# A change to a kernel

A Trainium2 kernel in raw Bass. Each change is traced through the code before it is run; then its result is given, and at the end why.

## The inputs

From the reference program:

~~~python
kernel_name = 'mk_gnn_resnorm_d1_gnn_r64_8cc6f9'
~~~

The reference program's inputs, by name, type and shape:

~~~text
x: float32 [100000, 128]
src: int32 [50000]
dst: int32 [50000]
edge_attr_20: float32 [50000, 20]
edge_weight: float32 [50000]
L0_gnn_W_in2f: float32 [128, 128]
L0_gnn_W_f1: float32 [20, 128]
L0_gnn_b_f1: float32 [128]
L0_gnn_W_f2: float32 [128, 128]
L0_gnn_b_f2: float32 [128]
L0_gnn_W_o1: float32 [128, 128]
L0_gnn_b_o1: float32 [128]
L0_gnn_W_o2: float32 [128, 128]
L0_gnn_b_o2: float32 [128]
~~~

## The kernel

This version passes the check below.

~~~python
import concourse.bass as bass
from concourse import mybir
from contextlib import ExitStack
def gnn_resnorm_kernel(nc, x, dstT, src, srcT, attrT, weightT, W_in2f, W_f1, b_f1, W_f2, b_f2,
                       W_o1, b_o1, W_o2, b_o2, out):
    f32, bf16, i32 = mybir.dt.float32, mybir.dt.bfloat16, mybir.dt.int32
    ALU = mybir.AluOpType
    ACT = mybir.ActivationFunctionType
    N, F = x.shape
    R, E = attrT.shape
    TE, NTILES = dstT.shape
    T = 4
    GE = T * TE
    NG = E // GE
    U = 4
    V = 6
    VS = 3
    NI = NG // U
    LEAD = 9
    NM = NI - LEAD
    assert NI * U == NG and NG * GE == E and NTILES * TE == E and F == 128
    MIX = ((0, (0, 1)), (1, (2,)), (2, (3, 4)), (3, (5,)))
    RING = (LEAD + 1) * U
    assert V % VS == 0 and V % 2 == 0 and 0 <= NG - NM * V <= U
    DUMP = GE
    CN = 12
    Q = CN // 4
    NCH = N // (128 * CN)
    NPP = NCH * CN
    ND = 128 * NPP
    TP, TN = 80, 2
    assert ND + TP * TN == N
    NS = 4
    KN = NCH // NS
    assert NCH == KN * NS + 1
    LOG2 = 0.6931471805599453
    EPS = 1e-5
    assert N + DUMP < (1 << 24)
    agg_dram = nc.dram_tensor("agg_dram", [N + DUMP, F], f32, kind="Internal").ap()
    ZN = 12
    NZ = (N + DUMP) // (128 * ZN)
    ZREST = N + DUMP - NZ * 128 * ZN
    assert ZREST % ZN == 0 and ZREST // ZN <= 128
    def chunked(a):
        return a[0:ND, :].rearrange("(p c) f -> p (c f)", c=NPP)
    def rest(a):
        return a[ND:N, :].rearrange("(p c) f -> p (c f)", c=TN)
    x_ch, agg_ch, out_ch = chunked(x), chunked(agg_dram), chunked(out)
    def wait(engine, semaphore, count):
        if not isinstance(count, int) or count > 0:
            engine.wait_ge(semaphore, count)
    def after(i, j):
        return (i, j + 1) if j + 1 < U else (i + 1, 0)
    ctx = ExitStack()
    with ctx:
        def sb(name, shape, dt=f32):
            return ctx.enter_context(nc.sbuf_tensor(name, shape, dt))
        def sem(name):
            return ctx.enter_context(nc.semaphore(name))
        w_in = sb("w_in", [F, F])
        w_f1 = sb("w_f1", [R, F])
        w_f2 = sb("w_f2", [F, F])
        w_o1 = sb("w_o1", [F, F])
        w_o2 = sb("w_o2", [F, F])
        bf1_col = sb("bf1_col", [F, 1])
        bo1_col = sb("bo1_col", [F, 1])
        b_rows = sb("b_rows", [1, 2, F])
        c_rows = sb("c_rows", [1, 2, F])
        c_parts = sb("c_parts", [1, 2, 3, F], bf16)
        c3 = sb("c3", [3, 2, T, F], bf16)
        ones3 = sb("ones3", [3, 128], bf16)
        neg_bf1, neg_bo1 = sb("neg_bf1", [F, 1]), sb("neg_bo1", [F, 1])
        left_f1, left_o1 = sb("left_f1", [F, 1]), sb("left_o1", [F, 1])
        ident = sb("ident", [128, 128])
        zeros = sb("zeros", [128, ZN * F])
        weight = sb("weight", [TE, NTILES])
        src_col = sb("src_col", [TE, NTILES], i32)
        src_f = sb("src_f", [TE, NTILES])
        dump_i = sb("dump_i", [TE, T], i32)
        dump = sb("dump", [TE, T])
        not_after = sb("not_after", [TE, GE])
        dst_idx = [sb(f"dst_idx{j}", [TE, T], i32) for j in range(U)]
        attr = [sb(f"attr{j}", [R, GE]) for j in range(U)]
        xg = [sb(f"xg{j}", [TE, T, F]) for j in range(U)]
        e1 = sb("e1", [F, GE])
        s1 = [sb(f"s1_{k}", [F, GE]) for k in range(2)]
        xt = [sb(f"xt{k}", [F, GE]) for k in range(2)]
        h = sb("h", [TE, T, F])
        msg = sb("msg", [128, RING * T * F])
        src_row = [sb(f"src_row{v}", [128, GE], i32) for v in range(VS)]
        SAME_AT = [TE * t * (t + 1) // 2 for t in range(T + 1)]
        same = [sb(f"same{k}", [TE, SAME_AT[T]]) for k in range(2)]
        rank = [sb(f"rank{k}", [TE, T]) for k in range(2)]
        dumped = sb("dumped", [TE, T])
        agg_idx = [sb(f"agg_idx{v}", [TE, T], i32) for v in range(VS)]
        sums = [sb(f"sums{v}", [TE, T, F]) for v in range(VS)]
        xn = [sb(f"xn{s}", [128, CN, F]) for s in range(NS)]
        an, rows_out = ([msg[:, n * CN * F:(n + 1) * CN * F].rearrange("p (c f) -> p c f", c=CN)
                         for n in range(a, a + NS)] for a in (0, NS))
        at = [sb(f"at{k}", [F, 512]) for k in range(2)]
        s2 = [sb(f"s2_{k}", [F, 512]) for k in range(2)]
        e2 = [sb(f"e2_{k}", [F, 512]) for k in range(2)]
        stats = sb("stats", [128, CN, 6])
        dmean = sb("dmean", [128, CN])
        msum = [sb(f"msum{k}", [128, CN]) for k in range(2)]
        m2 = sb("m2", [128, CN])
        var = [sb(f"var{k}", [128, CN]) for k in range(2)]
        rstd0 = [sb(f"rstd0_{k}", [128, CN]) for k in range(2)]
        newton = sb("newton", [128, CN])
        rstd = [sb(f"rstd{k}", [128, CN]) for k in range(2)]
        nmr = [sb(f"nmr{k}", [128, CN]) for k in range(2)]
        bank = [ctx.enter_context(nc.psum_tensor(f"bank{n}", [128, 512], f32)) for n in range(8)]
        z1_ps, xt_ps, h_ps, w_ps, sum_ps = bank[0:5]
        c_ps = bank[7]
        at_ps, z2_ps, y_ps = bank[0:2], bank[2:4], bank[4:6]
        weights_in = sem("weights_in")
        edges_in = sem("edges_in")
        c3_in = sem("c3_in")
        dst_in = [sem(f"dst_in{j}") for j in range(U)]
        src_in = [sem(f"src_in{v}") for v in range(VS)]
        attr_in = [sem(f"attr_in{j}") for j in range(U)]
        xg_in = [sem(f"xg_in{j}") for j in range(U)]
        zeroed = sem("zeroed")
        added = sem("added")
        xn_in = [sem(f"xn_in{s}") for s in range(NS)]
        an_in = [sem(f"an_in{s}") for s in range(NS)]
        out_done = [sem(f"out_done{s}") for s in range(NS)]
        zeros_set = sem("zeros_set")
        pool_consts = sem("pool_consts")
        dve_consts = sem("dve_consts")
        left_ready = sem("left_ready")
        split_step = sem("split_step")
        c_parts_ready = sem("c_parts_ready")
        gather_turns = sem("gather_turns")
        add_turns = sem("add_turns")
        z1_ready = sem("z1_ready")
        abs1_ready = sem("abs1_ready")
        e1_ready = sem("e1_ready")
        l1_ready = sem("l1_ready")
        s1_ready = sem("s1_ready")
        xtp_ready = sem("xtp_ready")
        xt_ready = sem("xt_ready")
        hp_ready = sem("hp_ready")
        h_ready = sem("h_ready")
        w_ready = sem("w_ready")
        msg_ready = sem("msg_ready")
        same_ready = sem("same_ready")
        dumped_ready = sem("dumped_ready")
        agg_idx_ready = sem("agg_idx_ready")
        sump_ready = sem("sump_ready")
        sums_ready = sem("sums_ready")
        atp_ready = sem("atp_ready")
        at_ready = sem("at_ready")
        z2_ready = sem("z2_ready")
        abs2_ready = sem("abs2_ready")
        e2_ready = sem("e2_ready")
        l2_ready = sem("l2_ready")
        s2_ready = sem("s2_ready")
        y_ready = sem("y_ready")
        xy_ready = sem("xy_ready")
        stat_step = sem("stat_step")
        var_ready = sem("var_ready")
        lnvar_ready = sem("lnvar_ready")
        rough_ready = sem("rough_ready")
        norm_step = sem("norm_step")
        rstd_ready = sem("rstd_ready")
        norm_ready = sem("norm_ready")
        rows_ready = sem("rows_ready")
        normalise_turns = sem("normalise_turns")
        N_WEIGHTS = 9
        def batch(k, s, q, back):
            n = Q * s + q - back
            turns = n // (Q * NS)
            n -= turns * Q * NS
            return NS * (k + turns) + n // Q, n // Q, n % Q, Q * NS * (k + turns) + n
        def b_slot(s, q):
            return (Q * s + q) % 2
        def real(*at_batch):
            return not isinstance(at_batch[3], int) or at_batch[3] >= 0
        def node_loop(engine, step):
            for s in range(NS):
                for q in range(Q):
                    step(0, s, q)
            with engine.Fori(1, KN) as k:
                for s in range(NS):
                    for q in range(Q):
                        step(k, s, q)
            for q in range(Q):
                step(KN, 0, q)
        LAST = (KN, 0, Q - 1)
        REST = Q * NCH
        RS, RB = 1, REST % 2
        block = ctx.enter_context(nc.Block())
        @block.sync
        def _(sp):
            for j in range(U):
                sp.dma_start(dst_idx[j][:, :], dstT[:, j * T:(j + 1) * T]).then_inc(dst_in[j], 16)
                sp.dma_start(attr[j][:, :], attrT[:, j * GE:(j + 1) * GE]).then_inc(attr_in[j], 16)
            for t, a in ((w_f1, W_f1), (w_in, W_in2f), (w_f2, W_f2), (w_o1, W_o1), (w_o2, W_o2)):
                sp.dma_start(t[:, :], a).then_inc(weights_in, 16)
            sp.dma_start(bf1_col[:, :], b_f1.rearrange("(p a) -> p a", a=1)).then_inc(weights_in, 16)
            sp.dma_start(bo1_col[:, :], b_o1.rearrange("(p a) -> p a", a=1)).then_inc(weights_in, 16)
            sp.dma_start(b_rows[:, 0, :], b_f2.rearrange("(a n) -> a n", a=1)).then_inc(weights_in, 16)
            sp.dma_start(b_rows[:, 1, :], b_o2.rearrange("(a n) -> a n", a=1)).then_inc(weights_in, 16)
            sp.dma_start(weight[:, :], weightT).then_inc(edges_in, 16)
            sp.dma_start(src_col[:, :], srcT).then_inc(edges_in, 16)
            for v in range(VS):
                sp.dma_start(src_row[v][:, :], src[v * GE:(v + 1) * GE].partition_broadcast(128)).then_inc(src_in[v], 16)
            sp.wait_ge(c_parts_ready, 1)
            for k in range(2):
                for t in range(T):
                    sp.dma_start(c3[:, k, t, :], c_parts[0:1, k, :, :]).then_inc(c3_in, 16)
            def next_front(i, j):
                sp.wait_ge(xg_in[j], 16 * T * (i + 1))
                sp.dma_start(dst_idx[j][:, :], dstT[:, bass.ds((i + 1) * U * T + j * T, T)]).then_inc(dst_in[j], 16)
                sp.wait_ge(z1_ready, U * i + j + 1)
                sp.dma_start(attr[j][:, :], attrT[:, bass.ds((i + 1) * U * GE + j * GE, GE)]).then_inc(attr_in[j], 16)
            def next_back(s, b):
                m = V * s + b
                sp.wait_ge(same_ready, m + 1)
                sp.dma_start(src_row[b % VS][:, :],
                             src[bass.ds((m + VS) * GE, GE)].partition_broadcast(128)).then_inc(src_in[b % VS], 16)
            zero_ch = agg_dram[0:NZ * 128 * ZN, :].rearrange("(p c) f -> p (c f)", p=128)
            sp.wait_ge(zeros_set, 1)
            sp.dma_start(agg_dram[NZ * 128 * ZN:N + DUMP, :].rearrange("(p c) f -> p (c f)", c=ZN),
                         zeros[0:ZREST // ZN, :]).then_inc(zeroed, 16)
            def zero(n):
                sp.dma_start(zero_ch[:, bass.ds(n * ZN * F, ZN * F)], zeros[:, :]).then_inc(zeroed, 16)
            for n in range(NZ % LEAD):
                zero(n)
            with sp.Fori(0, LEAD) as i:
                for j in range(U):
                    for n in range(j * (NZ // LEAD) // U, (j + 1) * (NZ // LEAD) // U):
                        zero(i * (NZ // LEAD) + NZ % LEAD + n)
                    next_front(i, j)
            with sp.Fori(0, NM - 1) as s:
                for j, backs in MIX:
                    next_front(LEAD + s, j)
                    for b in backs:
                        next_back(s, b)
            for b in range(NG - V * (NM - 1) - VS):
                next_back(NM - 1, b)
            def load_x(c, s):
                sp.dma_start(xn[s][:, :, :].rearrange("p c f -> p (c f)"),
                             x_ch[:, bass.ds(c * CN * F, CN * F)]).then_inc(xn_in[s], 16)
            def load_agg(c, s):
                sp.dma_start(an[s][:, :, :].rearrange("p c f -> p (c f)"),
                             agg_ch[:, bass.ds(c * CN * F, CN * F)]).then_inc(an_in[s], 16)
            def store(c, s):
                sp.dma_start(out_ch[:, bass.ds(c * CN * F, CN * F)],
                             rows_out[s][:, :, :].rearrange("p c f -> p (c f)")).then_inc(out_done[s], 16)
            def step(c, s):
                if not isinstance(c, int) or c >= 2:
                    sp.wait_ge(rows_ready, c - 1)
                    store(c - 2, (s - 2) % NS)
                    if not isinstance(c, int) or c + 2 < NCH:
                        load_x(c + 2, (s + 2) % NS)
                sp.wait_ge(atp_ready, Q * (c + 1))
                if not isinstance(c, int) or c + 4 < NCH:
                    load_agg(c + 4, s)
            for s in range(NS):
                load_x(s, s)
            sp.wait_ge(added, 16 * NTILES)
            for s in range(NS):
                load_agg(s, s)
            for s in range(NS):
                step(s, s)
            with sp.Fori(1, KN - 1) as k:
                for s in range(NS):
                    step(NS * k + s, s)
            for s in range(NS):
                step(NS * (KN - 1) + s, s)
                if s == RS:
                    sp.dma_start(an[RS][0:TP, 0:TN, :].rearrange("p c f -> p (c f)"), rest(agg_dram)).then_inc(an_in[RS], 16)
            step(NCH - 1, 0)
            sp.dma_start(xn[RS][0:TP, 0:TN, :].rearrange("p c f -> p (c f)"), rest(x)).then_inc(xn_in[RS], 16)
            sp.wait_ge(rows_ready, NCH - 1)
            store(NCH - 2, (NCH - 2) % NS)
            sp.wait_ge(rows_ready, NCH)
            store(NCH - 1, 0)
            sp.wait_ge(rows_ready, NCH + 1)
            sp.dma_start(rest(out), rows_out[RS][0:TP, 0:TN, :].rearrange("p c f -> p (c f)")).then_inc(out_done[RS], 16)
            for s in range(NS):
                sp.wait_ge(out_done[s], 16 * (KN + (s in (0, RS))))
        @block.gpsimd
        def _(pool):
            def gather(i, j, tiles):
                for t in tiles:
                    pool.indirect_dma_start(
                        out=xg[j][:, t, :], out_offset=None, in_=x,
                        in_offset=bass.IndirectOffsetOnAxis(ap=dst_idx[j][:, t:t + 1], axis=0),
                    ).then_inc(xg_in[j], 16)
            def ready_to_gather(i, j):
                pool.wait_ge(dst_in[j], 16 * (i + 1))
                wait(pool, xtp_ready, U * (i - 1) + j + 1)
                pool.sem_inc(gather_turns, 1)
            def add(s, b):
                m = V * s + b
                pool.wait_ge(agg_idx_ready, m + 1)
                pool.wait_ge(sums_ready, m + 1)
                wait(pool, added, 16 * T * m)
                pool.sem_inc(add_turns, 1)
                for t in range(T):
                    pool.indirect_dma_start(
                        out=agg_dram, in_=sums[b % VS][:, t, :], in_offset=None,
                        out_offset=bass.IndirectOffsetOnAxis(ap=agg_idx[b % VS][:, t:t + 1], axis=0),
                        compute_op=ALU.add,
                    ).then_inc(added, 16)
            nc.gpsimd.memset(ident[:, :], 0.0).then_inc(pool_consts, 1)
            nc.gpsimd.memset(not_after[:, :], 1.0).then_inc(pool_consts, 1)
            ready_to_gather(0, 0)
            gather(0, 0, range(T))
            pool.wait_ge(pool_consts, 2)
            pool.affine_select(out=ident[:, :], in_=ident[:, :], compare_op=ALU.not_equal, fill=1.0,
                               base=0, pattern=[[-1, 128]], channel_multiplier=1).then_inc(pool_consts, 1)
            pool.affine_select(out=not_after[:, :], in_=not_after[:, :], compare_op=ALU.is_ge, fill=0.0,
                               base=GE - TE, pattern=[[-1, GE]], channel_multiplier=1).then_inc(pool_consts, 1)
            pool.iota(dump_i[:, :], pattern=[[TE, T]], base=N, channel_multiplier=1).then_inc(pool_consts, 1)
            for j in range(1, U):
                ready_to_gather(0, j)
                gather(0, j, range(T))
            with pool.Fori(1, LEAD + 1) as i:
                for j in range(U):
                    ready_to_gather(i, j)
                    gather(i, j, range(T))
            pool.wait_ge(zeroed, 16 * (NZ + 1))
            pool.sem_inc(add_turns, 1)
            def add_and_gather(s):
                for b in range(V):
                    add(s, b)
                    for g in range(b * U * T // V, (b + 1) * U * T // V):
                        if g % T == 0:
                            ready_to_gather(LEAD + s + 1, g // T)
                        gather(LEAD + s + 1, g // T, (g % T,))
            add_and_gather(0)
            with pool.Fori(1, NM - 1) as s:
                add_and_gather(s)
            for b in range(NG - V * (NM - 1)):
                add(NM - 1, b)
            def normalise(c, s, stores, P=128, C=CN):
                wait(pool, out_done[s], 16 * stores)
                pool.wait_ge(norm_ready, c + 1)
                pool.sem_inc(normalise_turns, 1)
                for r in range(C):
                    last = nc.gpsimd.tensor_scalar(rows_out[s][0:P, r, :], xn[s][0:P, r, :], rstd[s % 2][0:P, r:r + 1],
                                                   nmr[s % 2][0:P, r:r + 1], ALU.mult, ALU.add)
                last.then_inc(rows_ready, 1)
            for s in range(NS):
                normalise(s, s, 0)
            with pool.Fori(1, KN) as k:
                for s in range(NS):
                    normalise(NS * k + s, s, k)
            normalise(NCH - 1, 0, KN)
            normalise(NCH, RS, KN, TP, TN)
        @block.tensor
        def _(pe):
            pe.wait_ge(weights_in, 16 * N_WEIGHTS)
            pe.wait_ge(dve_consts, 1)
            nc.tensor.matmul(c_ps[0:1, 0:F], left_f1[:, :], w_f2[:, :], start=True, stop=True)
            nc.tensor.matmul(c_ps[0:1, F:2 * F], left_o1[:, :], w_o2[:, :], start=True, stop=True).then_inc(left_ready, 1)
            pe.wait_ge(pool_consts, 5)
            pe.wait_ge(c3_in, 16 * 2 * T)
            def filter_in(i, j):
                n = U * i + j
                pe.wait_ge(attr_in[j], 16 * (i + 1))
                wait(pe, s1_ready, n)
                nc.tensor.matmul(z1_ps[:, 0:GE], w_f1[:, :], attr[j][:, :], start=True, stop=True).then_inc(z1_ready, 1)
                pe.wait_ge(xg_in[j], 16 * T * (i + 1))
                wait(pe, xt_ready, n)
                for t in range(T):
                    last = nc.tensor.transpose(xt_ps[:, t * TE:(t + 1) * TE], xg[j][:, t, :], ident[0:TE, 0:TE])
                last.then_inc(xtp_ready, 1)
            def message(i, j):
                n = U * i + j
                pe.wait_ge(xt_ready, n + 1)
                wait(pe, h_ready, n)
                for t in range(T):
                    last = nc.tensor.matmul(h_ps[0:TE, t * F:(t + 1) * F], xt[j % 2][:, t * TE:(t + 1) * TE],
                                            w_in[:, :], start=True, stop=True)
                last.then_inc(hp_ready, 1)
                wait(pe, msg_ready, n)
                pe.wait_ge(s1_ready, n + 1)
                nc.tensor.matmul(w_ps[0:TE, :], ones3[:, 0:TE], c3[:, 0, :, :].rearrange("p t f -> p (t f)"),
                                 start=True, stop=False, skip_group_check=True)
                for t in range(T):
                    last = nc.tensor.matmul(w_ps[0:TE, t * F:(t + 1) * F], s1[j % 2][:, t * TE:(t + 1) * TE], w_f2[:, :],
                                            start=False, stop=(t == T - 1), skip_group_check=True)
                last.then_inc(w_ready, 1)
            def sum_group(s, b):
                m = V * s + b
                pe.wait_ge(same_ready, m + 1)
                wait(pe, sums_ready, m)
                for t in range(T):
                    for u in range(t, T):
                        last = nc.tensor.matmul(
                            sum_ps[0:TE, t * F:(t + 1) * F],
                            same[b % 2][:, SAME_AT[u] + t * TE:SAME_AT[u] + (t + 1) * TE],
                            msg[0:TE, bass.ds((m % RING) * (T * F) + u * F, F)], start=(u == t), stop=(u == T - 1))
                last.then_inc(sump_ready, 1)
            filter_in(0, 0)
            for j in range(U):
                filter_in(*after(0, j))
                message(0, j)
            with pe.Fori(1, LEAD) as i:
                for j in range(U):
                    filter_in(*after(i, j))
                    message(i, j)
            def both(s, last=False):
                for j, backs in MIX:
                    if not (last and j == U - 1):
                        filter_in(*after(LEAD + s, j))
                    message(LEAD + s, j)
                    for b in backs:
                        sum_group(s, b)
            both(0)
            with pe.Fori(1, NM - 1) as s:
                both(s)
            both(NM - 1, last=True)
            for b in range(V, NG - V * (NM - 1)):
                sum_group(NM - 1, b)
            pe.wait_ge(sums_ready, NG)
            def transpose_agg(c, s, q, b, k, P=128, tiles=4):
                pe.wait_ge(an_in[s], 16 * (k + 1))
                wait(pe, at_ready, b - 1)
                for t in range(tiles):
                    last = nc.tensor.transpose(at_ps[b_slot(s, q)][:, t * P:(t + 1) * P], an[s][0:P, 4 * q + t, :],
                                               ident[0:P, 0:P])
                last.then_inc(atp_ready, 1)
            def hidden(c, s, q, b, W=512):
                pe.wait_ge(at_ready, b + 1)
                wait(pe, s2_ready, b - 1)
                p = b_slot(s, q)
                nc.tensor.matmul(z2_ps[p][:, 0:W], w_o1[:, :], at[p][:, 0:W], start=True, stop=True).then_inc(z2_ready, 1)
            def update(c, s, q, b, P=128, tiles=4):
                pe.wait_ge(s2_ready, b + 1)
                wait(pe, xy_ready, b - 1)
                p = b_slot(s, q)
                nc.tensor.matmul(y_ps[p][0:P, 0:tiles * F], ones3[:, 0:P], c3[:, 1, 0:tiles, :].rearrange("p t f -> p (t f)"),
                                 start=True, stop=False, skip_group_check=True)
                for t in range(tiles):
                    last = nc.tensor.matmul(y_ps[p][0:P, t * F:(t + 1) * F], s2[p][:, t * P:(t + 1) * P], w_o2[:, :],
                                            start=False, stop=(t == tiles - 1), skip_group_check=True)
                last.then_inc(y_ready, 1)
            def step(k, s, q):
                transpose_agg(*batch(k, s, q, 0), k)
                for stage, back in ((hidden, 1), (update, 3)):
                    if real(*batch(k, s, q, back)):
                        stage(*batch(k, s, q, back))
            node_loop(pe, step)
            the_rest = (NCH, RS, 0, REST)
            transpose_agg(*the_rest, KN, TP, TN)
            hidden(*batch(*LAST, 0))
            update(*batch(*LAST, 2))
            hidden(*the_rest, TP * TN)
            update(*batch(*LAST, 1))
            update(*batch(*LAST, 0))
            update(*the_rest, TP, TN)
        @block.scalar
        def _(act):
            act.preload_act_table_set("natural_log_exp_and_others")
            act.wait_ge(weights_in, 16 * N_WEIGHTS)
            def abs1(i, j):
                n = U * i + j
                act.wait_ge(z1_ready, n + 1)
                wait(act, s1_ready, n)
                nc.scalar.activation(e1[:, :], z1_ps[:, 0:GE], ACT.Abs, bias=bf1_col[:, :]).then_inc(abs1_ready, 1)
            def exp1(i, j):
                act.wait_ge(abs1_ready, U * i + j + 1)
                nc.scalar.activation(e1[:, :], e1[:, :], ACT.Exp, scale=-1.0).then_inc(e1_ready, 1)
            def copy_xt(i, j):
                n = U * i + j
                act.wait_ge(xtp_ready, n + 1)
                wait(act, hp_ready, n - 1)
                nc.scalar.activation(xt[j % 2][:, :], xt_ps[:, 0:GE], ACT.Copy).then_inc(xt_ready, 1)
            def copy_h(i, j):
                n = U * i + j
                act.wait_ge(hp_ready, n + 1)
                wait(act, msg_ready, n)
                nc.scalar.activation(h[:, :, :].rearrange("p t f -> p (t f)"), h_ps[0:TE, :],
                                     ACT.Copy).then_inc(h_ready, 1)
            def ln1(i, j):
                act.wait_ge(e1_ready, U * i + j + 1)
                nc.scalar.activation(e1[:, :], e1[:, :], ACT.Ln, bias=1.0).then_inc(l1_ready, 1)
            def copy_sums(s, b):
                m = V * s + b
                act.wait_ge(sump_ready, m + 1)
                wait(act, added, 16 * T * (m - VS + 1))
                nc.scalar.activation(sums[b % VS][:, :, :].rearrange("p t f -> p (t f)"), sum_ps[0:TE, :],
                                     ACT.Copy).then_inc(sums_ready, 1)
            def front(i, j):
                abs1(*after(i, j))
                exp1(*after(i, j))
                copy_xt(*after(i, j))
                ln1(*after(i, j))
                copy_h(i, j)
            def both(s, last=False):
                for j, backs in MIX:
                    if last and j == U - 1:
                        copy_h(LEAD + s, j)
                    else:
                        front(LEAD + s, j)
                    for b in backs:
                        copy_sums(s, b)
            abs1(0, 0)
            exp1(0, 0)
            copy_xt(0, 0)
            ln1(0, 0)
            for j in range(U):
                front(0, j)
            with act.Fori(1, LEAD) as i:
                for j in range(U):
                    front(i, j)
            both(0)
            with act.Fori(1, NM - 1) as s:
                both(s)
            both(NM - 1, last=True)
            for b in range(V, NG - V * (NM - 1)):
                copy_sums(NM - 1, b)
            def copy_at(c, s, q, b, W=512):
                p = b_slot(s, q)
                act.wait_ge(atp_ready, b + 1)
                wait(act, z2_ready, b - 1)
                nc.scalar.activation(at[p][:, 0:W], at_ps[p][:, 0:W], ACT.Copy).then_inc(at_ready, 1)
            def abs2(c, s, q, b, W=512):
                p = b_slot(s, q)
                act.wait_ge(z2_ready, b + 1)
                wait(act, s2_ready, b - 1)
                nc.scalar.activation(e2[p][:, 0:W], z2_ps[p][:, 0:W], ACT.Abs, bias=bo1_col[:, :]).then_inc(abs2_ready, 1)
            def exp2(c, s, q, b, W=512):
                p = b_slot(s, q)
                act.wait_ge(abs2_ready, b + 1)
                nc.scalar.activation(e2[p][:, 0:W], e2[p][:, 0:W], ACT.Exp, scale=-1.0).then_inc(e2_ready, 1)
            def ln2(c, s, q, b, W=512):
                p = b_slot(s, q)
                act.wait_ge(e2_ready, b + 1)
                nc.scalar.activation(e2[p][:, 0:W], e2[p][:, 0:W], ACT.Ln, bias=1.0).then_inc(l2_ready, 1)
            def rough_rstd(c, s, P=128, C=CN):
                r0 = rstd0[s % 2][0:P, 0:C]
                act.wait_ge(var_ready, c + 1)
                nc.scalar.activation(r0, var[s % 2][0:P, 0:C], ACT.Ln).then_inc(lnvar_ready, 1)
                act.wait_ge(lnvar_ready, c + 1)
                nc.scalar.activation(r0, r0, ACT.Exp, scale=-0.5).then_inc(rough_ready, 1)
            def step(k, s, q):
                for stage, back in ((copy_at, 0), (abs2, 1), (ln2, 2), (exp2, 1)):
                    if real(*batch(k, s, q, back)):
                        stage(*batch(k, s, q, back))
                c, cs, cq, b = batch(k, s, q, 4)
                if cq == Q - 1 and real(c, cs, cq, b):
                    rough_rstd(c, cs)
            node_loop(act, step)
            the_rest = (NCH, RS, 0, REST)
            copy_at(*the_rest, TP * TN)
            abs2(*batch(*LAST, 0))
            ln2(*batch(*LAST, 1))
            exp2(*batch(*LAST, 0))
            rough_rstd(NCH - 2, NS - 1)
            abs2(*the_rest, TP * TN)
            exp2(*the_rest, TP * TN)
            ln2(*batch(*LAST, 0))
            ln2(*the_rest, TP * TN)
            rough_rstd(NCH - 1, 0)
            rough_rstd(NCH, RS, TP, TN)
        @block.vector
        def _(dve):
            nc.vector.memset(zeros[:, :], 0.0).then_inc(zeros_set, 1)
            nc.vector.memset(ones3[:, :], 1.0)
            dve.wait_ge(weights_in, 16 * N_WEIGHTS)
            nc.vector.tensor_scalar(neg_bf1[:, :], bf1_col[:, :], -1.0, None, ALU.mult)
            nc.vector.tensor_scalar(neg_bo1[:, :], bo1_col[:, :], -1.0, None, ALU.mult)
            nc.vector.tensor_scalar(left_f1[:, :], bf1_col[:, :], -LOG2, None, ALU.add)
            nc.vector.tensor_scalar(left_o1[:, :], bo1_col[:, :], -LOG2, None, ALU.add).then_inc(dve_consts, 1)
            dve.wait_ge(left_ready, 1)
            nc.vector.tensor_tensor(c_rows[:, :, :], c_ps[0:1, 0:2 * F].rearrange("p (k f) -> p k f", k=2),
                                    b_rows[:, :, :], ALU.add).then_inc(split_step, 1)
            for part in range(3):
                dve.wait_ge(split_step, 1 + 2 * part)
                nc.vector.tensor_copy(c_parts[:, :, part, :], c_rows[:, :, :]).then_inc(
                    c_parts_ready if part == 2 else split_step, 1)
                if part < 2:
                    dve.wait_ge(split_step, 2 + 2 * part)
                    nc.vector.tensor_tensor(c_rows[:, :, :], c_rows[:, :, :], c_parts[:, :, part, :],
                                            ALU.subtract).then_inc(split_step, 1)
            dve.wait_ge(edges_in, 16 * 2)
            nc.vector.tensor_copy(src_f[:, :], src_col[:, :]).then_inc(dve_consts, 1)
            dve.wait_ge(pool_consts, 5)
            nc.vector.tensor_copy(dump[:, :], dump_i[:, :]).then_inc(dve_consts, 1)
            dve.wait_ge(dve_consts, 3)
            def softplus1(i, j):
                n = U * i + j
                dve.wait_ge(l1_ready, n + 1)
                wait(dve, w_ready, n - 1)
                nc.vector.scalar_tensor_tensor(s1[j % 2][:, :], z1_ps[:, 0:GE], neg_bf1[:, :], e1[:, :],
                                               ALU.max, ALU.add).then_inc(s1_ready, 1)
            def message(i, j):
                dve.wait_ge(h_ready, U * i + j + 1)
                dve.wait_ge(w_ready, U * i + j + 1)
                ring = ((U * i + j) % RING) * (T * F)
                for t in range(T):
                    last = nc.vector.scalar_tensor_tensor(
                        msg[0:TE, bass.ds(ring + t * F, F)], w_ps[0:TE, t * F:(t + 1) * F],
                        weight[:, bass.ds(U * T * i + T * j + t, 1)], h[:, t, :], ALU.mult, ALU.mult)
                last.then_inc(msg_ready, 1)
            def mark(s, b):
                m = V * s + b
                dve.wait_ge(src_in[b % VS], 16 * (V // VS * s + b // VS + 1))
                wait(dve, sump_ready, m - 1)
                for u in range(T):
                    last = nc.vector.scalar_tensor_tensor(
                        same[b % 2][:, SAME_AT[u]:SAME_AT[u + 1]], src_row[b % VS][0:TE, 0:TE * (u + 1)],
                        src_f[:, bass.ds(T * m + u, 1)], not_after[:, GE - TE * (u + 1):GE],
                        ALU.is_equal, ALU.mult, accum_out=rank[b % 2][:, u:u + 1])
                last.then_inc(same_ready, 1)
            def index(s, b):
                m = V * s + b
                dve.wait_ge(same_ready, m + 1)
                nc.vector.scalar_tensor_tensor(dumped[:, :], rank[b % 2][:, :], 1.5, dump[:, :],
                                               ALU.is_gt, ALU.mult).then_inc(dumped_ready, 1)
                dve.wait_ge(dumped_ready, m + 1)
                wait(dve, added, 16 * T * (m - VS + 1))
                nc.vector.tensor_tensor(agg_idx[b % VS][:, :], dumped[:, :], src_f[:, bass.ds(T * m, T)],
                                        ALU.max).then_inc(agg_idx_ready, 1)
            def front(i, j):
                softplus1(*after(i, j))
                message(i, j)
            def both(s, last=False):
                for j, backs in MIX:
                    mark(s, backs[0])
                    if not (last and j == U - 1):
                        softplus1(*after(LEAD + s, j))
                    message(LEAD + s, j)
                    index(s, backs[0])
                    for b in backs[1:]:
                        mark(s, b)
                        index(s, b)
            softplus1(0, 0)
            for j in range(U):
                front(0, j)
            with dve.Fori(1, LEAD) as i:
                for j in range(U):
                    front(i, j)
            both(0)
            with dve.Fori(1, NM - 1) as s:
                both(s)
            both(NM - 1, last=True)
            for b in range(V, NG - V * (NM - 1)):
                mark(NM - 1, b)
                index(NM - 1, b)
            def softplus2(c, s, q, b, W=512):
                p = b_slot(s, q)
                dve.wait_ge(l2_ready, b + 1)
                wait(dve, y_ready, b - 1)
                nc.vector.scalar_tensor_tensor(s2[p][:, 0:W], z2_ps[p][:, 0:W], neg_bo1[:, :], e2[p][:, 0:W],
                                               ALU.max, ALU.add).then_inc(s2_ready, 1)
            def residual(c, s, q, b, loads, P=128, tiles=4):
                rows = xn[s][0:P, 4 * q:4 * q + tiles, :]
                if q == 0:
                    dve.wait_ge(xn_in[s], 16 * loads)
                dve.wait_ge(y_ready, b + 1)
                nc.vector.tensor_tensor(rows, y_ps[b_slot(s, q)][0:P, 0:tiles * F].rearrange("p (t f) -> p t f", t=tiles),
                                        rows, ALU.add).then_inc(xy_ready, 1)
                dve.wait_ge(xy_ready, b + 1)
                for r in range(4 * q, 4 * q + tiles):
                    last = nc.vector.bn_stats(stats[0:P, r, :], xn[s][0:P, r, :])
                return last
            def moments(c, s, P=128, C=CN):
                mean_e, m2_e, mean_o, m2_o = (stats[0:P, 0:C, m] for m in (1, 2, 4, 5))
                dve.wait_ge(stat_step, 4 * c + 1)
                nc.vector.tensor_tensor(dmean[0:P, 0:C], mean_e, mean_o, ALU.subtract)
                nc.vector.tensor_tensor(msum[s % 2][0:P, 0:C], mean_e, mean_o, ALU.add)
                nc.vector.tensor_tensor(m2[0:P, 0:C], m2_e, m2_o, ALU.add).then_inc(stat_step, 1)
                dve.wait_ge(stat_step, 4 * c + 2)
                nc.vector.tensor_tensor(dmean[0:P, 0:C], dmean[0:P, 0:C], dmean[0:P, 0:C], ALU.mult).then_inc(stat_step, 1)
                dve.wait_ge(stat_step, 4 * c + 3)
                nc.vector.scalar_tensor_tensor(m2[0:P, 0:C], dmean[0:P, 0:C], F / 4.0, m2[0:P, 0:C],
                                               ALU.mult, ALU.add).then_inc(stat_step, 1)
                dve.wait_ge(stat_step, 4 * c + 4)
                wait(dve, rstd_ready, c - 1)
                nc.vector.tensor_scalar(var[s % 2][0:P, 0:C], m2[0:P, 0:C], 1.0 / F, EPS,
                                        ALU.mult, ALU.add).then_inc(var_ready, 1)
            def refine(c, s, P=128, C=CN):
                r0, r, v = (a[s % 2][0:P, 0:C] for a in (rstd0, rstd, var))
                dve.wait_ge(rough_ready, c + 1)
                nc.vector.tensor_tensor(newton[0:P, 0:C], r0, r0, ALU.mult).then_inc(norm_step, 1)
                dve.wait_ge(norm_step, 2 * c + 1)
                nc.vector.scalar_tensor_tensor(newton[0:P, 0:C], newton[0:P, 0:C], -0.5, v,
                                               ALU.mult, ALU.mult).then_inc(norm_step, 1)
                dve.wait_ge(norm_step, 2 * c + 2)
                wait(dve, rows_ready, c - 1)
                nc.vector.scalar_tensor_tensor(r, newton[0:P, 0:C], 1.5, r0, ALU.add, ALU.mult).then_inc(rstd_ready, 1)
                dve.wait_ge(rstd_ready, c + 1)
                nc.vector.scalar_tensor_tensor(nmr[s % 2][0:P, 0:C], msum[s % 2][0:P, 0:C], -0.5, r,
                                               ALU.mult, ALU.mult).then_inc(norm_ready, 1)
            def sum_up(k, s, q):
                c, cs, cq, b = batch(k, s, q, 3)
                if real(c, cs, cq, b):
                    turn = k if Q * s + q >= 3 else k - 1
                    last = residual(c, cs, cq, b, turn + 1)
                    if cq == Q - 1:
                        last.then_inc(stat_step, 1)
                        moments(c, cs)
                c, cs, cq, b = batch(k, s, q, 5)
                if cq == Q - 1 and real(c, cs, cq, b):
                    refine(c, cs)
            def step(k, s, q):
                if real(*batch(k, s, q, 2)):
                    softplus2(*batch(k, s, q, 2))
                sum_up(k, s, q)
            node_loop(dve, step)
            the_rest = (NCH, RS, 0, REST)
            softplus2(*batch(*LAST, 1))
            residual(*batch(*LAST, 2), KN + 1)
            softplus2(*batch(*LAST, 0))
            residual(*batch(*LAST, 1), KN + 1)
            refine(NCH - 2, NS - 1)
            softplus2(*the_rest, TP * TN)
            residual(*batch(*LAST, 0), KN + 1).then_inc(stat_step, 1)
            moments(NCH - 1, 0)
            residual(*the_rest, KN + 1, TP, TN).then_inc(stat_step, 1)
            moments(NCH, RS, TP, TN)
            refine(NCH - 1, 0)
            refine(NCH, RS, TP, TN)
def kernel(x, src, dst, edge_attr_20, edge_weight, L0_gnn_W_in2f, L0_gnn_W_f1, L0_gnn_b_f1, L0_gnn_W_f2,
           L0_gnn_b_f2, L0_gnn_W_o1, L0_gnn_b_o1, L0_gnn_W_o2, L0_gnn_b_o2):
    import numpy as _np
    import concourse.bacc as _bacc
    from concourse import mybir as _mybir
    from concourse.bass_utils import run_bass_kernel_spmd as _run
    TILE = 125
    def tiled(a):
        return _np.ascontiguousarray(_np.asarray(a).reshape(-1, TILE).T)
    arrays = {
        "x": x, "dstT": tiled(dst), "src": src, "srcT": tiled(src),
        "attrT": _np.asarray(edge_attr_20).T, "weightT": tiled(edge_weight),
        "W_in2f": L0_gnn_W_in2f, "W_f1": L0_gnn_W_f1, "b_f1": L0_gnn_b_f1, "W_f2": L0_gnn_W_f2,
        "b_f2": L0_gnn_b_f2, "W_o1": L0_gnn_W_o1, "b_o1": L0_gnn_b_o1, "W_o2": L0_gnn_W_o2, "b_o2": L0_gnn_b_o2,
    }
    arrays = {k: _np.ascontiguousarray(v) for k, v in arrays.items()}
    nc = _bacc.Bacc("TRN2", target_bir_lowering=False, num_devices=1)
    args = [nc.dram_tensor(k, a.shape, _mybir.dt.from_np(a.dtype), kind="ExternalInput").ap()
            for k, a in arrays.items()]
    out = nc.dram_tensor("out", arrays["x"].shape, _mybir.dt.float32, kind="ExternalOutput").ap()
    gnn_resnorm_kernel(nc, *args, out)
    r = _run(nc, [arrays], core_ids=[0])
    return r.results[0]["out"]
~~~

## The check

Each version is built for the chip and then run in the instruction-level simulator with its race detector on. The run must end, and the outputs must be finite and agree with the reference within bounds. A version can fail by a data race, a semaphore race, a deadlock, NaN or inf, wrong values, a read of memory that it has not written, or a refusal by the build. The simulator fills memory that was never written with NaN and refuses most reads of bytes that still belong to an earlier tile.

## Change 1, to the kernel above

~~~diff
--- before.py
+++ after.py
@@ -32,6 +32,7 @@
     assert ND + TP * TN == N
     NS = 4
     KN = NCH // NS
+    assert Q * NS % 6 == 0
     assert NCH == KN * NS + 1
     LOG2 = 0.6931471805599453
     EPS = 1e-5
@@ -99,7 +100,7 @@
                          for n in range(a, a + NS)] for a in (0, NS))
         at = [sb(f"at{k}", [F, 512]) for k in range(2)]
         s2 = [sb(f"s2_{k}", [F, 512]) for k in range(2)]
-        e2 = [sb(f"e2_{k}", [F, 512]) for k in range(2)]
+        e2 = [sb(f"e2_{k}", [F, 512]) for k in range(3)]
         stats = sb("stats", [128, CN, 6])
         dmean = sb("dmean", [128, CN])
         msum = [sb(f"msum{k}", [128, CN]) for k in range(2)]
@@ -112,7 +113,7 @@
         bank = [ctx.enter_context(nc.psum_tensor(f"bank{n}", [128, 512], f32)) for n in range(8)]
         z1_ps, xt_ps, h_ps, w_ps, sum_ps = bank[0:5]
         c_ps = bank[7]
-        at_ps, z2_ps, y_ps = bank[0:2], bank[2:4], bank[4:6]
+        at_ps, z2_ps, y_ps = bank[0:2], bank[2:5], bank[5:7]
         weights_in = sem("weights_in")
         edges_in = sem("edges_in")
         c3_in = sem("c3_in")
@@ -158,11 +159,15 @@
         s2_ready = sem("s2_ready")
         y_ready = sem("y_ready")
         xy_ready = sem("xy_ready")
-        stat_step = sem("stat_step")
+        stats_ready = sem("stats_ready")
+        moments_ready = sem("moments_ready")
+        square_ready = sem("square_ready")
+        m2_ready = sem("m2_ready")
+        newton_1_ready = sem("newton_1_ready")
+        newton_2_ready = sem("newton_2_ready")
         var_ready = sem("var_ready")
         lnvar_ready = sem("lnvar_ready")
         rough_ready = sem("rough_ready")
-        norm_step = sem("norm_step")
         rstd_ready = sem("rstd_ready")
         norm_ready = sem("norm_ready")
         rows_ready = sem("rows_ready")
@@ -175,6 +180,8 @@
             return NS * (k + turns) + n // Q, n // Q, n % Q, Q * NS * (k + turns) + n
         def b_slot(s, q):
             return (Q * s + q) % 2
+        def z_slot(s, q):
+            return (Q * s + q) % 3
         def real(*at_batch):
             return not isinstance(at_batch[3], int) or at_batch[3] >= 0
         def node_loop(engine, step):
@@ -428,9 +435,9 @@
                 last.then_inc(atp_ready, 1)
             def hidden(c, s, q, b, W=512):
                 pe.wait_ge(at_ready, b + 1)
-                wait(pe, s2_ready, b - 1)
-                p = b_slot(s, q)
-                nc.tensor.matmul(z2_ps[p][:, 0:W], w_o1[:, :], at[p][:, 0:W], start=True, stop=True).then_inc(z2_ready, 1)
+                wait(pe, s2_ready, b - 2)
+                p, z = b_slot(s, q), z_slot(s, q)
+                nc.tensor.matmul(z2_ps[z][:, 0:W], w_o1[:, :], at[p][:, 0:W], start=True, stop=True).then_inc(z2_ready, 1)
             def update(c, s, q, b, P=128, tiles=4):
                 pe.wait_ge(s2_ready, b + 1)
                 wait(pe, xy_ready, b - 1)
@@ -522,18 +529,18 @@
                 wait(act, z2_ready, b - 1)
                 nc.scalar.activation(at[p][:, 0:W], at_ps[p][:, 0:W], ACT.Copy).then_inc(at_ready, 1)
             def abs2(c, s, q, b, W=512):
-                p = b_slot(s, q)
+                z = z_slot(s, q)
                 act.wait_ge(z2_ready, b + 1)
-                wait(act, s2_ready, b - 1)
-                nc.scalar.activation(e2[p][:, 0:W], z2_ps[p][:, 0:W], ACT.Abs, bias=bo1_col[:, :]).then_inc(abs2_ready, 1)
+                wait(act, s2_ready, b - 2)
+                nc.scalar.activation(e2[z][:, 0:W], z2_ps[z][:, 0:W], ACT.Abs, bias=bo1_col[:, :]).then_inc(abs2_ready, 1)
             def exp2(c, s, q, b, W=512):
-                p = b_slot(s, q)
+                z = z_slot(s, q)
                 act.wait_ge(abs2_ready, b + 1)
-                nc.scalar.activation(e2[p][:, 0:W], e2[p][:, 0:W], ACT.Exp, scale=-1.0).then_inc(e2_ready, 1)
+                nc.scalar.activation(e2[z][:, 0:W], e2[z][:, 0:W], ACT.Exp, scale=-1.0).then_inc(e2_ready, 1)
             def ln2(c, s, q, b, W=512):
-                p = b_slot(s, q)
+                z = z_slot(s, q)
                 act.wait_ge(e2_ready, b + 1)
-                nc.scalar.activation(e2[p][:, 0:W], e2[p][:, 0:W], ACT.Ln, bias=1.0).then_inc(l2_ready, 1)
+                nc.scalar.activation(e2[z][:, 0:W], e2[z][:, 0:W], ACT.Ln, bias=1.0).then_inc(l2_ready, 1)
             def rough_rstd(c, s, P=128, C=CN):
                 r0 = rstd0[s % 2][0:P, 0:C]
                 act.wait_ge(var_ready, c + 1)
@@ -544,7 +551,7 @@
                 for stage, back in ((copy_at, 0), (abs2, 1), (ln2, 2), (exp2, 1)):
                     if real(*batch(k, s, q, back)):
                         stage(*batch(k, s, q, back))
-                c, cs, cq, b = batch(k, s, q, 4)
+                c, cs, cq, b = batch(k, s, q, 5)
                 if cq == Q - 1 and real(c, cs, cq, b):
                     rough_rstd(c, cs)
             node_loop(act, step)
@@ -646,10 +653,10 @@
                 mark(NM - 1, b)
                 index(NM - 1, b)
             def softplus2(c, s, q, b, W=512):
-                p = b_slot(s, q)
+                p, z = b_slot(s, q), z_slot(s, q)
                 dve.wait_ge(l2_ready, b + 1)
                 wait(dve, y_ready, b - 1)
-                nc.vector.scalar_tensor_tensor(s2[p][:, 0:W], z2_ps[p][:, 0:W], neg_bo1[:, :], e2[p][:, 0:W],
+                nc.vector.scalar_tensor_tensor(s2[p][:, 0:W], z2_ps[z][:, 0:W], neg_bo1[:, :], e2[z][:, 0:W],
                                                ALU.max, ALU.add).then_inc(s2_ready, 1)
             def residual(c, s, q, b, loads, P=128, tiles=4):
                 rows = xn[s][0:P, 4 * q:4 * q + tiles, :]
@@ -658,67 +665,88 @@
                 dve.wait_ge(y_ready, b + 1)
                 nc.vector.tensor_tensor(rows, y_ps[b_slot(s, q)][0:P, 0:tiles * F].rearrange("p (t f) -> p t f", t=tiles),
                                         rows, ALU.add).then_inc(xy_ready, 1)
+            def statistics(c, s, q, b, P=128, tiles=4):
                 dve.wait_ge(xy_ready, b + 1)
                 for r in range(4 * q, 4 * q + tiles):
                     last = nc.vector.bn_stats(stats[0:P, r, :], xn[s][0:P, r, :])
-                return last
+                last.then_inc(stats_ready, 1)
             def moments(c, s, P=128, C=CN):
                 mean_e, m2_e, mean_o, m2_o = (stats[0:P, 0:C, m] for m in (1, 2, 4, 5))
-                dve.wait_ge(stat_step, 4 * c + 1)
+                dve.wait_ge(stats_ready, Q * (c + 1) if P == 128 else REST + 1)
                 nc.vector.tensor_tensor(dmean[0:P, 0:C], mean_e, mean_o, ALU.subtract)
                 nc.vector.tensor_tensor(msum[s % 2][0:P, 0:C], mean_e, mean_o, ALU.add)
-                nc.vector.tensor_tensor(m2[0:P, 0:C], m2_e, m2_o, ALU.add).then_inc(stat_step, 1)
-                dve.wait_ge(stat_step, 4 * c + 2)
-                nc.vector.tensor_tensor(dmean[0:P, 0:C], dmean[0:P, 0:C], dmean[0:P, 0:C], ALU.mult).then_inc(stat_step, 1)
-                dve.wait_ge(stat_step, 4 * c + 3)
+                nc.vector.tensor_tensor(m2[0:P, 0:C], m2_e, m2_o, ALU.add).then_inc(moments_ready, 1)
+            def square_dmean(c, s, P=128, C=CN):
+                dve.wait_ge(moments_ready, c + 1)
+                nc.vector.tensor_tensor(dmean[0:P, 0:C], dmean[0:P, 0:C], dmean[0:P, 0:C], ALU.mult).then_inc(square_ready, 1)
+            def join_m2(c, s, P=128, C=CN):
+                dve.wait_ge(square_ready, c + 1)
                 nc.vector.scalar_tensor_tensor(m2[0:P, 0:C], dmean[0:P, 0:C], F / 4.0, m2[0:P, 0:C],
-                                               ALU.mult, ALU.add).then_inc(stat_step, 1)
-                dve.wait_ge(stat_step, 4 * c + 4)
+                                               ALU.mult, ALU.add).then_inc(m2_ready, 1)
+            def variance(c, s, P=128, C=CN):
+                dve.wait_ge(m2_ready, c + 1)
                 wait(dve, rstd_ready, c - 1)
                 nc.vector.tensor_scalar(var[s % 2][0:P, 0:C], m2[0:P, 0:C], 1.0 / F, EPS,
                                         ALU.mult, ALU.add).then_inc(var_ready, 1)
-            def refine(c, s, P=128, C=CN):
-                r0, r, v = (a[s % 2][0:P, 0:C] for a in (rstd0, rstd, var))
+            def newton_1(c, s, P=128, C=CN):
+                r0 = rstd0[s % 2][0:P, 0:C]
                 dve.wait_ge(rough_ready, c + 1)
-                nc.vector.tensor_tensor(newton[0:P, 0:C], r0, r0, ALU.mult).then_inc(norm_step, 1)
-                dve.wait_ge(norm_step, 2 * c + 1)
-                nc.vector.scalar_tensor_tensor(newton[0:P, 0:C], newton[0:P, 0:C], -0.5, v,
-                                               ALU.mult, ALU.mult).then_inc(norm_step, 1)
-                dve.wait_ge(norm_step, 2 * c + 2)
+                nc.vector.tensor_tensor(newton[0:P, 0:C], r0, r0, ALU.mult).then_inc(newton_1_ready, 1)
+            def newton_2(c, s, P=128, C=CN):
+                dve.wait_ge(newton_1_ready, c + 1)
+                nc.vector.scalar_tensor_tensor(newton[0:P, 0:C], newton[0:P, 0:C], -0.5, var[s % 2][0:P, 0:C],
+                                               ALU.mult, ALU.mult).then_inc(newton_2_ready, 1)
+            def newton_3(c, s, P=128, C=CN):
+                dve.wait_ge(newton_2_ready, c + 1)
                 wait(dve, rows_ready, c - 1)
-                nc.vector.scalar_tensor_tensor(r, newton[0:P, 0:C], 1.5, r0, ALU.add, ALU.mult).then_inc(rstd_ready, 1)
+                nc.vector.scalar_tensor_tensor(rstd[s % 2][0:P, 0:C], newton[0:P, 0:C], 1.5, rstd0[s % 2][0:P, 0:C],
+                                               ALU.add, ALU.mult).then_inc(rstd_ready, 1)
+            def shift(c, s, P=128, C=CN):
                 dve.wait_ge(rstd_ready, c + 1)
-                nc.vector.scalar_tensor_tensor(nmr[s % 2][0:P, 0:C], msum[s % 2][0:P, 0:C], -0.5, r,
+                nc.vector.scalar_tensor_tensor(nmr[s % 2][0:P, 0:C], msum[s % 2][0:P, 0:C], -0.5, rstd[s % 2][0:P, 0:C],
                                                ALU.mult, ALU.mult).then_inc(norm_ready, 1)
-            def sum_up(k, s, q):
-                c, cs, cq, b = batch(k, s, q, 3)
-                if real(c, cs, cq, b):
+            def chunk_work(k, s, q, parts):
+                for back, part in parts:
+                    c, cs, cq, b = batch(k, s, q, back)
+                    if cq == Q - 1 and real(c, cs, cq, b):
+                        part(c, cs)
+            def step(k, s, q):
+                if real(*batch(k, s, q, 3)):
                     turn = k if Q * s + q >= 3 else k - 1
-                    last = residual(c, cs, cq, b, turn + 1)
-                    if cq == Q - 1:
-                        last.then_inc(stat_step, 1)
-                        moments(c, cs)
-                c, cs, cq, b = batch(k, s, q, 5)
-                if cq == Q - 1 and real(c, cs, cq, b):
-                    refine(c, cs)
-            def step(k, s, q):
+                    residual(*batch(k, s, q, 3), turn + 1)
+                chunk_work(k, s, q, ((7, shift), (4, moments), (5, variance), (6, newton_1)))
                 if real(*batch(k, s, q, 2)):
                     softplus2(*batch(k, s, q, 2))
-                sum_up(k, s, q)
+                chunk_work(k, s, q, ((4, square_dmean), (6, newton_2)))
+                if real(*batch(k, s, q, 3)):
+                    statistics(*batch(k, s, q, 3))
+                chunk_work(k, s, q, ((4, join_m2), (6, newton_3)))
             node_loop(dve, step)
-            the_rest = (NCH, RS, 0, REST)
+            the_rest, last, before = (NCH, RS, 0, REST), (NCH - 1, 0), (NCH - 2, NS - 1)
+            residual(*batch(*LAST, 2), KN + 1)
+            variance(*before)
             softplus2(*batch(*LAST, 1))
-            residual(*batch(*LAST, 2), KN + 1)
+            statistics(*batch(*LAST, 2))
+            residual(*batch(*LAST, 1), KN + 1)
+            newton_1(*before)
             softplus2(*batch(*LAST, 0))
-            residual(*batch(*LAST, 1), KN + 1)
-            refine(NCH - 2, NS - 1)
+            newton_2(*before)
+            statistics(*batch(*LAST, 1))
+            newton_3(*before)
+            residual(*batch(*LAST, 0), KN + 1)
+            shift(*before)
             softplus2(*the_rest, TP * TN)
-            residual(*batch(*LAST, 0), KN + 1).then_inc(stat_step, 1)
-            moments(NCH - 1, 0)
-            residual(*the_rest, KN + 1, TP, TN).then_inc(stat_step, 1)
-            moments(NCH, RS, TP, TN)
-            refine(NCH - 1, 0)
-            refine(NCH, RS, TP, TN)
+            statistics(*batch(*LAST, 0))
+            moments(*last)
+            square_dmean(*last)
+            join_m2(*last)
+            variance(*last)
+            residual(*the_rest, KN + 1, TP, TN)
+            statistics(*the_rest, TP, TN)
+            for part in (newton_1, newton_2, newton_3, shift):
+                part(*last)
+            for part in (moments, square_dmean, join_m2, variance, newton_1, newton_2, newton_3, shift):
+                part(NCH, RS, TP, TN)
 def kernel(x, src, dst, edge_attr_20, edge_weight, L0_gnn_W_in2f, L0_gnn_W_f1, L0_gnn_b_f1, L0_gnn_W_f2,
            L0_gnn_b_f2, L0_gnn_W_o1, L0_gnn_b_o1, L0_gnn_W_o2, L0_gnn_b_o2):
     import numpy as _np
~~~

### Trace

1. The diff, in order.
- `assert Q * NS % 6 == 0`.
- `e2` goes from two SBUF buffers to three.
- `z2_ps` becomes banks 2-4 and `y_ps` banks 5-6.
- `stat_step` and `norm_step` are replaced by `stats_ready`, `moments_ready`, `square_ready`, `m2_ready`, `newton_1_ready` and `newton_2_ready`.
- `z_slot` is new.
- `hidden`, `abs2`, `exp2`, `ln2` and `softplus2` use z slots, and the `s2_ready` waits loosen to `b - 2`.
- ScalarE `rough_rstd` moves from back 4 to back 5.
- VectorE `residual` is split from `statistics`. `moments` becomes four parts and `refine` four parts, run by `chunk_work`.
- The VectorE tail is rewritten.

2. Constants. `ND + TP * TN == N` with ND = 1536*NCH and NCH = 4*KN+1 fits N = 100000, giving NCH = 65 and KN = 16; the steps below use these values. Q = 3 and Q*NS = 12, so the new assert holds. The shape of the loop does not depend on KN beyond the last index.

3. Space. `e2` adds 2048 bytes per partition. With E = 50000 (NG = 100 satisfies the `NG - NM * V` assert) the large items are msg 81920, xn 24576, same 10000, xg 8192, attr 8000, zeros 6144, sums 6144, src_row 6000, e2 6144, at and s2 8192, xt and s1 8000, weights 2560, the three NTILES arrays 4800, and about 14000 more. The total is near 195000 bytes against roughly 208 KiB usable, so it fits. Six semaphores come and two go.

4. Banks. `z2_ps[2]` is bank 4, the old `sum_ps`. Its last readers are the `copy_sums` activations. PE issues `pe.wait_ge(sums_ready, NG)` before the node phase, which closes that reuse. Banks 5 and 6 have no earlier user, and `c_ps` stays on bank 7.

5. Does a z slot repeat too early? z = (3s+q)%3 equals b%3, and the rest batch 195 gives 0 = z_slot(1,0). `hidden(b)` overwrites what batch b-3 used. `wait(pe, s2_ready, b - 2)` means `softplus2(b-3)` has completed, and that one waited on `l2_ready`, which follows `abs2(b-3)`. `abs2(b)` overwrites e2 under the same wait. `at[p]` and `s2[p]` keep their two-deep waits (`z2_ready, b - 1` and `y_ready, b - 1`). This closes.

6. VectorE loop, with step index n = 12k + 3s + q. Step n runs `residual(n-3)`, then parts for the chunk whose last batch is B = 3c+2: shift at n = B+7, moments, square_dmean and join_m2 at B+4, variance at B+5, newton_1/2/3 at B+6. `softplus2(n-2)` and `statistics(n-3)` sit between. For c = 0 (B = 2): statistics of batch 2 at n = 5 brings `stats_ready` to 3; moments at n = 6 waits for 3, and batch 3's statistics come later in that step. Exact.

7. Could `statistics(B+1)` overwrite `stats` while moments reads it? `square_dmean` lies between them and waits `moments_ready, c + 1`. For `dmean`, variance waits `m2_ready` before the next moments. For `m2`, `newton_1(c)` waits on `rough_ready`, which follows `var_ready`, before moments(c+1). `var` and `rstd0` are protected by `wait(dve, rstd_ready, c - 1)` in variance. `rstd` and `nmr` are protected by `rows_ready, c - 1`. These close.

8. Does moving `rough_rstd` create a cycle inside the loop? At n = B+5 ScalarE waits for variance(c), which VectorE issues in its step n after `residual(n-3)`. That needs `update(n-3)`, which PE issues after `hidden(n-1)`; the latter needs `at_ready` n, produced by ScalarE in step n-1. No cycle. `newton_3(c)` waits `rows_ready` c-1, which needs shift(c-2) at step B+1, already issued. A middle trip runs.

9. The last trip. `node_loop` runs k = 0, then `Fori(1, KN)` for k = 1..15, then `step(KN, 0, q)` for q = 0, 1, 2: n = 192, 193, 194. The parts, by `cq == Q - 1`:
- n = 192: back 4 gives b = 188, so moments/square/join of chunk 62. Back 7 gives 185, so shift of chunk 61.
- n = 193: back 5 gives 188, variance of chunk 62.
- n = 194: back 6 gives 188, newton_1/2/3 of chunk 62. `residual(191)` and `statistics(191)` run, completing chunk 63's statistics. Back 4 gives b = 190, cq = 1, so no moments here.
The moments of chunk 63 (B = 191) belong to n = 195, and so does shift of chunk 62 (188 + 7). Neither is in the loop.

10. Does the tail supply them? `before` is `(NCH - 2, NS - 1)` = (63, 3). The tail begins `residual(*batch(*LAST, 2), KN + 1)`, which is batch 192, then `variance(*before)`. There is no `moments(*before)`, `square_dmean(*before)` or `join_m2(*before)` anywhere, and no shift of chunk 62 either: the tail's only shifts are `shift(*before)` for 63, `part(*last)` for 64 and the rest for 65.

11. Semaphore value. `variance` issues `dve.wait_ge(m2_ready, c + 1)` = 64. `m2_ready` is incremented only in `join_m2`, which has run for chunks 0..62, so it stands at 63. The next `join_m2` calls, for 64 and 65, are behind this wait on the same VectorE program. The wait can never be met. Before it, `residual(192)` needs `y_ready` 193. PE's tail issues `hidden(194)` first, needing `at_ready` 195, which ScalarE's loop gives, and `s2_ready` 193, which `softplus2(192)` at n = 194 gives. Then `update(192)` runs, so VectorE does reach the blocked wait.

12. Others stuck with it. ScalarE's `rough_rstd(NCH - 2, NS - 1)` waits `var_ready` 64 and has 63. GpSimd's `normalise` for chunk 62 waits `norm_ready` 63, but shifts ran for chunks 0..61 only, so it has 62. SP then waits for `rows_ready` 63 and never finishes. Either missing call alone stops the program.

13. Weighing. Slots, banks and loop waits hold, and no race appeared before the tail. The missing drain step for n = 195 blocks on every schedule: VectorE waits for `m2_ready` 64 at 63. A hang is the forecast.

Verdict before the run: it deadlocks (chance of passing: 3 in 100).

### Result

The version deadlocked.

~~~text
DeadlockException: Deadlock detected!
simulate(): machine quiescent with 7 timeline(s) still parked — deadlock:
  Core 0: DVE waits for an instruction of its own.
  The program has branches, so an instruction said to be still to come may never run.
  Core 0: DVE is stuck at I-5101 (EventSemaphore, just before kernel.py:689): m2_ready (Sem168) is 63 and must be >= 64. DVE I-5147 (TensorScalarPtr, kernel.py:684) would add 1, but comes 31 instructions after this wait, on the same engine; 1 more instruction would add to it.
  Core 0: ACT is stuck at I-3550 (Activation, kernel.py:547): var_ready (Sem171) is 63 and must be >= 64. DVE I-5102 (TensorScalarPtr, kernel.py:689) would add 1, but comes 1 instruction after I-5101, where DVE is stuck; 2 more instructions would add to it.
  Core 0: PL is stuck at I-1307 (EventSemaphore, just before kernel.py:352): norm_ready (Sem175) is 62 and must be >= 63. DVE I-5131 (TensorScalarPtr, kernel.py:706) would add 1, but comes 20 instructions after I-5101, where DVE is stuck; 2 more instructions would add to it.
  Core 0: PE is stuck at I-2773 (EventSemaphore, just before kernel.py:445): s2_ready (Sem162) is 193 and must be >= 194. DVE I-5105 (TensorScalarPtr, kernel.py:659) would add 1, but comes 3 instructions after I-5101, where DVE is stuck; 2 more instructions would add to it.
  Core 0: SP is stuck at I-520 (DMACopy, kernel.py:257): rows_ready (Sem176) is 62 and must be >= 63. PL I-1285 (TensorScalarPtr, kernel.py:352) adds 1 on each pass of its loop, and PL is stuck in that loop at I-1307; 5 more instructions would add to it.
~~~

## Trying a fix

Steps 9 to 11 found it: DVE's `m2_ready` wait, 63 against 64, is `variance(*before)` without chunk 63's `join_m2`. PL's `norm_ready`, 62 against 63, is the missing `shift` of chunk 62. The tail needs both, plus chunk 63's `moments` and `square_dmean`, before `statistics` of batch 192.

~~~diff
--- before.py
+++ after.py
@@ -725,4 +725,8 @@
             the_rest, last, before = (NCH, RS, 0, REST), (NCH - 1, 0), (NCH - 2, NS - 1)
             residual(*batch(*LAST, 2), KN + 1)
+            shift(NCH - 3, NS - 2)
+            moments(*before)
+            square_dmean(*before)
+            join_m2(*before)
             variance(*before)
             softplus2(*batch(*LAST, 1))
~~~

`moments` finds `stats_ready` at exactly 192, and `square_dmean` waits for it before batch 192 rewrites `stats`. `shift` of chunk 62 finds `rstd_ready` 63. `join_m2` then supplies 64, `variance` releases ScalarE, and `norm_ready` 63 releases GpSimd and SP. The later tail waits also count out, up to `stats_ready` 196 for the rest. No space is added. The remaining risk is a race that the deadlock hid in the reordered loop. Chance of passing: 90 in 100.

The patched version passed the check.

The run confirms the cause: with those calls the tail completes, the deadlock is gone, and no race shows. It was not run on a chip. The patch cures the fault. The cause asks too much "before `statistics` of batch 192": `shift` of chunk 62 need not come that early. `moments` must be complete by then, which the wait in `square_dmean` sees to, and `join_m2` must come ahead of `variance(*before)`, which here stands before that `statistics`. Placed back to back, the parts forgo the interleaving of `step`, where `softplus2` precedes `square_dmean` and `statistics` precedes `join_m2`; the tail could follow that order if `variance(*before)` moved behind `join_m2`.

## Why change 1 failed

The rule comes from the code: the tail must issue every part whose step falls after the loop's last index. Before the change, `moments` ran at back 3 and `refine` at back 5, so the turns 191 + 3 and 188 + 5 still fell inside the loop. A chip would hang as well: the Trainium skill's hang page lists unsatisfiable semaphore waits as a cause (not run).

The trace in hindsight. The forecast was right, and for the right cause: steps 9 to 11 decided it. Step 11 is wrong to give `hidden(194)` a wait for `s2_ready` 193. That `hidden` waits `b - 2`, so 192; 193 is what `update(192)` waits for, and both are met. Nor is `hidden(194)` the first call of PE's tail: `transpose_agg` of the rest batch comes before it, and the first result shows PE past both, at the wait of `update(193)`. Step 12's claim that a missing `shift` alone would also stop the program holds on recount: 65 increments against a last wait for 66 (not run). The first result settles that the loop does not block before the tail, and the patched version's pass bears out the slots and waits of steps 4 to 8 under the check. Step 3's E = 50000 is consistent with the asserts, and the verdict does not rest on it.

To carry over. When a stage of a software-pipelined loop gets a larger lag, list for each stage the last chunk the loop serves and check that the hand-written tail issues that stage for every later chunk, ahead of any wait in the same program that needs its count.
